# A change to a kernel

A Trainium2 kernel in Tile. Each change is traced through the code before it is run; then its result is given, and at the end why.

## The inputs

From the reference program:

~~~python
kernel_name = 'mk_conv_seq_d4_conv_nhwc256_015a15'
~~~

The reference program's inputs, by name, type and shape:

~~~text
x: float32 [4, 64, 256, 256]
L0_conv_z: float32 [1, 256, 33]
L0_conv_Xw1: float32 [33, 64]
L0_conv_Xb1: float32 [64]
L0_conv_Xw2: float32 [64, 64]
L0_conv_Xb2: float32 [64]
L0_conv_Xw3: float32 [64, 64]
L0_conv_Xb3: float32 [64]
L0_conv_Xwo: float32 [64, 64]
L0_conv_Xfreq: float32 [1, 64]
L0_conv_Yw1: float32 [33, 64]
L0_conv_Yb1: float32 [64]
L0_conv_Yw2: float32 [64, 64]
L0_conv_Yb2: float32 [64]
L0_conv_Yw3: float32 [64, 64]
L0_conv_Yb3: float32 [64]
L0_conv_Ywo: float32 [64, 64]
L0_conv_Yfreq: float32 [1, 64]
L0_conv_bias: float32 [64]
L1_conv_z: float32 [1, 256, 33]
L1_conv_Xw1: float32 [33, 64]
L1_conv_Xb1: float32 [64]
L1_conv_Xw2: float32 [64, 64]
L1_conv_Xb2: float32 [64]
L1_conv_Xw3: float32 [64, 64]
L1_conv_Xb3: float32 [64]
L1_conv_Xwo: float32 [64, 64]
L1_conv_Xfreq: float32 [1, 64]
L1_conv_Yw1: float32 [33, 64]
L1_conv_Yb1: float32 [64]
L1_conv_Yw2: float32 [64, 64]
L1_conv_Yb2: float32 [64]
L1_conv_Yw3: float32 [64, 64]
L1_conv_Yb3: float32 [64]
L1_conv_Ywo: float32 [64, 64]
L1_conv_Yfreq: float32 [1, 64]
L1_conv_bias: float32 [64]
L2_conv_v: float32 [2, 1, 1, 256, 256]
L2_conv_conv_w: float32 [2, 64, 64]
L2_conv_tau: float32 [2, 1, 1, 256, 256]
L3_conv_z: float32 [1, 256, 33]
L3_conv_Xw1: float32 [33, 64]
L3_conv_Xb1: float32 [64]
L3_conv_Xw2: float32 [64, 64]
L3_conv_Xb2: float32 [64]
L3_conv_Xw3: float32 [64, 64]
L3_conv_Xb3: float32 [64]
L3_conv_Xwo: float32 [64, 64]
L3_conv_Xfreq: float32 [1, 64]
L3_conv_Yw1: float32 [33, 64]
L3_conv_Yb1: float32 [64]
L3_conv_Yw2: float32 [64, 64]
L3_conv_Yb2: float32 [64]
L3_conv_Yw3: float32 [64, 64]
L3_conv_Yb3: float32 [64]
L3_conv_Ywo: float32 [64, 64]
L3_conv_Yfreq: float32 [1, 64]
L3_conv_bias: float32 [64]
~~~

## The kernel

This version passes the check below.

~~~python
import math
import numpy as np
import concourse.bass as bass
import concourse.tile as tile
from concourse import mybir
from concourse._compat import with_exitstack
F32 = mybir.dt.float32
F32R = mybir.dt.float32r
AF = mybir.ActivationFunctionType
ALU = mybir.AluOpType
PSUM = bass.MemoryType.PSUM
DRAM = bass.MemoryType.DRAM
B, C, S, EMB, ORD = 4, 64, 256, 33, 64
P = 128
ROW = S + P
GT = 8
BUFS = {"res": 1, "y": 3, "co": 2}
INV_2PI = float(np.float32(1.0 / (2.0 * math.pi)))
MAGIC = float(1.5 * 2.0**23)
C1 = 6.28125
C2 = 2028.0 / 2.0**20
C3 = float(np.float32(2.0 * math.pi - C1 - C2))
PI_IN = float(np.nextafter(np.float32(math.pi), np.float32(0)))
def ap(t, offset, dims):
    return bass.AP(tensor=t.tensor, offset=t.offset + offset, ap=dims)
@with_exitstack
def conv_seq_kernel(ctx, tc, x, fz, fw, bias, decay, haar, haar_row, factors, vt, taut, wmix, out):
    nc = tc.nc
    const = ctx.enter_context(tc.tile_pool(name="const", bufs=1))
    dram = ctx.enter_context(tc.tile_pool(name="dram", bufs=1, space=DRAM))
    hbt = const.tile([P, P], F32, name="hbt")
    hb = const.tile([P, P], F32R, name="hb")
    hrow = const.tile([P, 2, P], F32, name="hrow")
    nc.sync.dma_start(hbt, haar[0])
    nc.sync.dma_start(hrow, haar_row)
    hsinv, ident = hrow[:, 0, :], hrow[:, 1, :]
    wb = const.tile([P, 2, P], F32, name="wb")
    nc.vector.memset(wb, 0.0)
    for r in range(2):
        nc.sync.dma_start(wb[r * C : (r + 1) * C, r, :], wmix)
    bsb = const.tile([P, 3, C], F32, name="bsb")
    nc.sync.dma_start(bsb, ap(bias, 0, [[0, P], [C, 3], [1, C]]))
    scales = dram.tile([S // 4 // GT, P, 2, GT, 16], F32, name="scales")
    pads = [dram.tile([C, 2, ROW], F32, name=f"pad{layer}") for layer in range(3)]
    with tc.tile_pool(name="filt", bufs=2) as fp, tc.tile_pool(name="fps", bufs=4, space=PSUM) as fps:
        signs = fp.tile([P, P], F32, name="signs", bufs=1)
        nc.sync.dma_start(signs, haar[1])
        nc.scalar.copy(hb, signs)
        vts = fp.tile([P, 2, S // 4, 16], F32, name="vts", bufs=1)
        nc.scalar.dma_start(vts[:, 0], vt)
        nc.scalar.dma_start(vts[:, 1], taut)
        fac = fp.tile([P, 2, S // 4, 16], F32, name="fac", bufs=1)
        nc.scalar.dma_start(fac, factors)
        dsb = fp.tile([C, S], F32, name="dsb", bufs=1)
        nc.sync.dma_start(dsb, decay)
        zs, ws = [], []
        for layer in range(3):
            z = fp.tile([EMB, S + 2 * ORD], F32, name=f"z{layer}", tag="z", bufs=3)
            nc.sync.dma_start(z, fz[layer])
            w = fp.tile([ORD, 2, 3 * ORD + 4], F32, name=f"w{layer}", tag="w", bufs=3)
            nc.sync.dma_start(w, fw[layer])
            zs.append(z)
            ws.append(w)
        cur = {}
        both = [(layer, axis) for layer in range(3) for axis in range(2)]
        for step in range(3):
            for layer, axis in both:
                z, w = zs[layer], ws[layer]
                ps = fps.tile([ORD, S], F32, name=f"fp{step}_{layer}_{axis}", tag="fps")
                if step == 0:
                    nc.tensor.matmul(ps, z[:, S + axis * ORD : S + (axis + 1) * ORD], z[:, :S], start=True, stop=True)
                else:
                    nc.tensor.matmul(
                        ps, w[:, axis, (step - 1) * ORD : step * ORD], cur[layer, axis], start=True, stop=True
                    )
                par = 3 * ORD
                u = fp.tile([ORD, S], F32, name=f"u{step}_{layer}_{axis}", tag="u", bufs=3)
                nc.vector.tensor_scalar(
                    u, ps, w[:, axis, par + step : par + step + 1], w[:, axis, par + 3 : par + 4], ALU.add, ALU.mult
                )
                k = fp.tile([ORD, S], F32, name=f"k{step}_{layer}_{axis}", tag="k", bufs=3)
                nc.vector.tensor_scalar(k, u, INV_2PI, MAGIC, ALU.mult, ALU.add)
                nc.vector.tensor_scalar(k, k, -MAGIC, None, ALU.add)
                for c in (C1, C2, C3):
                    nc.vector.scalar_tensor_tensor(u, k, -c, u, ALU.mult, ALU.add)
                nc.vector.tensor_scalar(u, u, PI_IN, -PI_IN, ALU.min, ALU.max)
                h = fp.tile([ORD, S], F32, name=f"h{step}_{layer}_{axis}", tag="h", bufs=12)
                nc.scalar.activation(h, u, AF.Sin)
                cur[layer, axis] = h
        for layer, axis in both:
            w = ws[layer]
            ps = fps.tile([C, S], F32, name=f"fo_{layer}_{axis}", tag="fps")
            nc.tensor.matmul(ps, w[:, axis, 2 * ORD : 3 * ORD], cur[layer, axis], start=True, stop=True)
            f = fp.tile([C, ROW], F32, name=f"f_{layer}_{axis}", tag="f")
            nc.vector.memset(f[:, S:], 0.0)
            nc.vector.scalar_tensor_tensor(
                f[:, :S], ps, 1.0 / (2 * S) if axis == 0 else 1.0, dsb, ALU.mult, ALU.mult
            )
            nc.sync.dma_start(pads[layer][:, axis, :], f)
        for i in range(2):
            nc.vector.tensor_mul(vts[:, i], vts[:, i], fac[:, i])
            nc.sync.dma_start(
                scales[:, :, i].rearrange("n p g j -> p n (g j)"), vts[:, i].rearrange("p (n g) j -> p n (g j)", g=GT)
            )
    zpool = ctx.enter_context(tc.tile_pool(name="zpool", bufs=1))
    tp = ctx.enter_context(tc.tile_pool(name="toep", bufs=5))
    io = ctx.enter_context(tc.tile_pool(name="io", bufs=2))
    mx = ctx.enter_context(tc.tile_pool(name="mx", bufs=2))
    psm = ctx.enter_context(tc.tile_pool(name="psm", bufs=4, space=PSUM))
    psx = ctx.enter_context(tc.tile_pool(name="psx", bufs=2, space=PSUM))
    z = zpool.tile([P, 2, S, C], F32, name="z")
    sd = zpool.tile([P, 8, 2, 2, P], F32, name="sd")
    keep = [dram.tile([C, P, 2, 2, P], F32, name=f"keep{b}") for b in range(B)]
    coef = [dram.tile([2, C, P, S], F32, name=f"coef{b}") for b in range(B)]
    late = dram.tile([C, P, 2, S], F32, name="late")
    def toeplitz(layer, c, name):
        t = tp.tile([P, 2, S], F32, name=name, tag="toep")
        nc.sync.dma_start(t, ap(pads[layer], c * 2 * ROW, [[1, P], [ROW, 2], [1, S]]))
        return t
    def bank(name):
        return psm.tile([P, 2, S], F32, name=name, tag="mm")
    def contract(ps, src, t):
        for m in range(2):
            nc.tensor.matmul(ps[:, m, :], src[:, 0, m * P : (m + 1) * P], t[:, ::-1], start=True, stop=False)
            nc.tensor.matmul(ps[:, m, P:], src[:, 1, m * P : (m + 1) * P], t[:, : P - 1 : -1], start=False, stop=True)
    def first(b, st, key, layer, new):
        def run(c):
            s = st[c]
            ps = bank(f"p{new}_{b}_{c}")
            contract(ps, s[key], s[layer][:, 0, :])
            a = io.tile([P, 2, S], F32, name=f"{new}_{b}_{c}", tag="mid")
            nc.scalar.copy(a, ps)
            s[new] = a
        return run
    def second(b, st, key, layer, res, new, tag, ahead=None):
        def run(c):
            s = st[c]
            if ahead is not None:
                s[ahead] = toeplitz(ahead, c, f"t{ahead}_{b}_{c}")
            ps = bank(f"p{new}_{b}_{c}")
            contract(ps, s[key], s[layer][:, 1, :])
            y = io.tile([P, 2, S], F32, name=f"{new}_{b}_{c}", tag=tag, bufs=BUFS[tag])
            nc.vector.scalar_tensor_tensor(y, s[res], bsb[:, layer, c : c + 1], ps, ALU.mult, ALU.add)
            s[new] = y
        return run
    def butterfly(b):
        d = mx.tile([P, 2, C], F32, name=f"bfly_{b}", tag="mag")
        nc.vector.tensor_sub(d, z[:, :, 0, :], z[:, :, 1, :])
        nc.vector.tensor_add(z[:, :, 0, :], z[:, :, 0, :], z[:, :, 1, :])
        nc.vector.tensor_copy(z[:, :, 1, :], d)
    events = []
    def at(tick, place, run, unit):
        events.append((tick, place, len(events), run, unit))
    def stream(stages, ticks):
        for unit, tick in enumerate(ticks):
            for s, stage in enumerate(stages):
                if stage is not None:
                    at(tick + s, -s, stage, unit)
    def convolutions(b, ticks):
        st = {}
        def load(c):
            xt = io.tile([P, 2, S], F32, name=f"x_{b}_{c}", tag="in", bufs=4)
            nc.sync.dma_start(xt, x[b, c].rearrange("(k p) w -> p k w", p=P))
            st[c] = {"x": xt, 0: toeplitz(0, c, f"t0_{b}_{c}")}
        last_second = second(b, st, "a1", 1, "y0", "y1", "res")
        def pairs(c):
            last_second(c)
            v = st.pop(c)["y1"].rearrange("p k (w e) -> p k w e", e=2)
            t = sd[:, c % 8]
            nc.vector.tensor_add(t[:, :, 0, :], v[:, :, :, 0], v[:, :, :, 1])
            nc.vector.tensor_sub(t[:, :, 1, :], v[:, :, :, 0], v[:, :, :, 1])
            nc.scalar.dma_start(keep[b][c], t)
        def levels(steps):
            def run(n):
                t = sd[:, n % 2 * 4 : n % 2 * 4 + 4]
                for step in steps:
                    v = t[:, :, :, 0, :].rearrange("p c k (w e) -> p (c k) w e", e=2 * step)
                    even, odd = v[:, :, :, 0], v[:, :, :, step]
                    nc.vector.tensor_sub(odd, even, odd)
                    nc.vector.scalar_tensor_tensor(even, even, 2.0, odd, ALU.mult, ALU.subtract)
            return run
        def down(c):
            ps = bank(f"pz_{b}_{c}")
            flat = "p k w -> p (k w)"
            nc.tensor.matmul(
                ps.rearrange(flat), hbt, sd[:, c % 8].rearrange("p k e w -> p (k e w)"), start=True, stop=True
            )
            t = io.tile([P, 2, S], F32, name=f"co_{b}_{c}", tag="co", bufs=BUFS["co"])
            nc.scalar.copy(t, ps)
            nc.sync.dma_start(coef[b][:, c].rearrange("k p w -> p k w"), t)
        stream(
            [load, first(b, st, "x", 0, "a0"), second(b, st, "a0", 0, "x", "y0", "y", ahead=1), first(b, st, "y0", 1, "a1"), pairs],
            ticks,
        )
        for n in range(C // 4):
            end = ticks[4 * n + 3] + 4
            for s, steps in enumerate([(1,), (2, 4), (8, 16, 32, 64)]):
                at(end + 1 + s, 1, levels(steps), n)
            for j in range(4):
                at(end + 4 + j, 2, down, 4 * n + j)
        return ticks[-1] + 11
    def mixing(b, start, n_act):
        st = {}
        def load(g):
            f = mx.tile([P, 2, S], F32, name=f"f_{b}_{g}", tag="f", bufs=3)
            nc.sync.dma_start(f, coef[b].rearrange("k c p w -> (k c) p w")[:, 2 * g : 2 * g + 2])
            st[g] = {"f": f}
            if g % GT == 0:
                t = mx.tile([P, 2, GT, 16], F32, name=f"vt_{b}_{g}", tag="vt")
                nc.sync.dma_start(t, scales[g // GT])
                st["vt", g // GT] = t
        def scale(g, i):
            return st["vt", g // GT][:, i, g % GT, :]
        def over(g, i, n):
            return scale(g, i)[:, :n].unsqueeze(2).to_broadcast([P, n, C])
        def mix(g):
            f = st[g]["f"]
            ps = psx.tile([P, 2, 2, S], F32, name=f"px_{b}_{g}", tag="mix")
            for q in range(2):
                for h in range(2):
                    nc.tensor.matmul(
                        ps[:, h, q, :],
                        f[:, q, h * P : (h + 1) * P],
                        wb.rearrange("p r n -> p (r n)"),
                        start=True,
                        stop=True,
                    )
            if g == 0:
                one, two = ps[:, :, 0, :P], ps[:, :, 0, P:]
                d = mx.tile([P, 2, P], F32, name=f"d_{b}", tag="mag")
                nc.vector.tensor_copy(d, two)
                nc.vector.tensor_sub(two, one, d)
                nc.vector.tensor_add(one, one, d)
            f4 = mx.tile([P, 16, C], F32, name=f"f4_{b}_{g}", tag="f4")
            px = ps.rearrange("p h q (r i o) -> p (h q r i) o", r=2, i=2)
            n = 16 - n_act
            nc.vector.tensor_tensor(f4[:, :n], px[:, :n], over(g, 0, n), ALU.mult)
            for j in range(n, 16):
                nc.scalar.mul(f4[:, j], px[:, j], scale(g, 0)[:, j : j + 1])
            st[g]["f4"] = f4
        def shrink(g):
            f4 = st[g]["f4"]
            mag = mx.tile([P, 16, C], F32, name=f"mag_{b}_{g}", tag="mag")
            nc.scalar.activation(mag, f4, AF.Abs)
            nc.scalar.activation(f4, f4, AF.Sign)
            nc.vector.tensor_sub(mag, mag, over(g, 1, 16))
            st[g]["mag"] = mag
        def signed(g):
            mag = st[g]["mag"]
            nc.vector.scalar_tensor_tensor(mag, mag, 0.0, st[g]["f4"], ALU.max, ALU.mult)
        def add(g):
            parts = st.pop(g)["mag"].rearrange("p (h r i) o -> p h r i o", h=2, i=2)
            nc.vector.tensor_add(z[:, :, 4 * g : 4 * g + 4, :], parts[:, :, :, 0, :], parts[:, :, :, 1, :])
        for g in range(S // 4):
            at(start + g - 2, 0, load, g)
            for s, stage in enumerate([mix, shrink, signed, add]):
                at(start + g + s, -1 - s, stage, g)
    def inverse(b, start, put_off):
        st = {}
        def fetch(c):
            if c == 0:
                butterfly(b)
            r = mx.tile([P, 2, 2, P], F32, name=f"r_{b}_{c}", tag="f", bufs=3)
            nc.sync.dma_start(r, keep[b][c])
            a = mx.tile([P, 2, 2, P], F32, name=f"zc_{b}_{c}", tag="mag")
            nc.scalar.copy(a, z[:, :, :, c].rearrange("p h (i k) -> p h k i", k=2))
            st[c] = {"r": r, "z": a}
        def rows(c):
            a = st[c]["z"]
            ps = psm.tile([P, 2, 2, P], F32, name=f"pw_{b}_{c}", tag="mm")
            for m in range(2):
                nc.tensor.matmul(ps[:, m, 0, :], a[:, 0, m, :], hsinv, start=True, stop=True)
                nc.tensor.transpose(ps[:, m, 1, :], a[:, 1, m, :], ident)
            w = mx.tile([P, 2, 2, 2, P], F32R, name=f"w_{b}_{c}", tag="f4")
            nc.scalar.copy(w[:, 0], ps)
            nc.vector.tensor_tensor(w[:, 1], ps, w[:, 0].bitcast(F32), ALU.subtract)
            st[c]["w"] = w
            if not put_off:
                st[c][2] = toeplitz(2, c, f"t2_{b}_{c}")
        def cols(c):
            ps = psm.tile([P, 2, 2, P], F32, name=f"pu_{b}_{c}", tag="mm")
            flat = "p m e w -> p (m e w)"
            for i in range(2):
                nc.tensor.matmul(
                    ps.rearrange(flat), hb, st[c]["w"][:, i].rearrange(flat), start=(i == 0), stop=(i == 1)
                )
            t = io.tile([P, 2, 2, P], F32, name=f"t_{b}_{c}", tag="res", bufs=BUFS["res"])
            nc.vector.scalar_tensor_tensor(t, st[c]["r"], 0.5, ps, ALU.mult, ALU.add)
            u = io.tile([P, 2, S], F32, name=f"u_{b}_{c}", tag="y", bufs=BUFS["y"])
            v = u.rearrange("p m (w e) -> p m w e", e=2)
            nc.vector.tensor_add(v[:, :, :, 0], t[:, :, 0, :], t[:, :, 1, :])
            nc.vector.tensor_sub(v[:, :, :, 1], t[:, :, 0, :], t[:, :, 1, :])
            st[c]["u"] = u
        stages = [None, fetch, rows, cols]
        if put_off:
            stages.append(lambda c: nc.scalar.dma_start(late[c], st.pop(c)["u"]))
        else:
            stages += last(b, st)
        stream(stages, range(start - 1, start - 1 + C))
    def last(b, st):
        return [
            first(b, st, "u", 2, "a3"),
            second(b, st, "a3", 2, "u", "y3", "co"),
            lambda c: nc.scalar.dma_start(out[b, c].rearrange("(k p) w -> p k w", p=P), st.pop(c)["y3"]),
        ]
    def convolution(b, ticks):
        st = {}
        def load(c):
            u = io.tile([P, 2, S], F32, name=f"v_{b}_{c}", tag="in", bufs=4)
            nc.sync.dma_start(u, late[c])
            st[c] = {"u": u, 2: toeplitz(2, c, f"t2_{b}_{c}")}
        stream([load, *last(b, st)], ticks)
    def spread(begin, end, n=C):
        return [begin + i * (end - begin - 1) // (n - 1) for i in range(n)]
    groups = S // 4
    ready = convolutions(0, range(C))
    ahead = C
    start = ready + 3
    for b in range(B):
        mixing(b, start, 8 if b + 1 < B else 6)
        end = start + groups + 3
        if b + 1 < B:
            ticks = spread(ahead, end + 2)
            if b == B - 2:
                ticks = spread(ahead, end, 44) + spread(end, end + 49, 20)
            ready = convolutions(b + 1, ticks)
        else:
            convolution(b - 1, spread(start - 2, end + 2))
        inverse(b, end, put_off=b == B - 2)
        start = max(end + C, ready + 3)
        ahead = start - 3
    for _, _, _, stage, unit in sorted(events, key=lambda e: e[:3]):
        stage(unit)
def _haar_order():
    down = np.zeros((P, 2), np.int64)
    for q in range(2):
        down[0, q] = q
        n = 1
        while n < P:
            down[n : 2 * n, q] = 2 * n + q * n + np.arange(n)
            n *= 2
    local = np.zeros(P, np.int64)
    n = 1
    while n < P:
        length = P // n
        local[length // 2 :: length] = n + np.arange(n)
        n *= 2
    along = np.concatenate([local, P + np.arange(P)])
    return down.reshape(-1), along, local
def _haar_local():
    h = np.zeros((P, P))
    h[0] = 1.0 / 16.0
    n = 1
    while n < P:
        length = P // n
        for i in range(n):
            h[n + i, i * length : i * length + length // 2] = length**-0.5
            h[n + i, i * length + length // 2 : (i + 1) * length] = -(length**-0.5)
        n *= 2
    return h.astype(np.float32)
def _decay():
    t = np.linspace(0.0, 1.0, S)
    deltas = np.linspace(math.log(0.01) / 1.5, math.log(0.01) / 0.3, C)
    return np.exp(-t[None, :] * np.abs(deltas)[:, None]).astype(np.float32)[:, ::-1].copy()
def kernel(**inputs):
    import concourse.bacc as _bacc
    from concourse.bass_utils import run_bass_kernel_spmd as _run
    g = {k: np.asarray(v) for k, v in inputs.items()}
    def lay(a):
        return np.ascontiguousarray(a)
    layers = ("L0", "L1", "L3")
    fz, fw = [], []
    for n in layers:
        fz.append(np.concatenate([g[f"{n}_conv_z"][0, ::-1].T, g[f"{n}_conv_Xw1"], g[f"{n}_conv_Yw1"]], axis=1))
        axes = []
        for a in "XY":
            axes.append(
                np.concatenate(
                    [g[f"{n}_conv_{a}{w}"] for w in ("w2", "w3", "wo")]
                    + [g[f"{n}_conv_{a}{v}"].reshape(ORD, 1) for v in ("b1", "b2", "b3", "freq")],
                    axis=1,
                )
            )
        fw.append(np.stack(axes, axis=1))
    down, along, level = _haar_order()
    def coefficients(a):
        a = a.reshape(2, S, S)[:, down][:, :, along]
        return lay(a.reshape(2, S // 4, 4, 2, P).transpose(4, 1, 3, 2, 0).reshape(P, S // 4, 16))
    local = _haar_local()
    half = (local * np.where(np.arange(P) == 0, math.sqrt(2.0), 1.0)[:, None]).astype(np.float32)
    scaled = (half * np.float32(math.sqrt(0.5)))[level]
    rows = np.repeat(np.abs(local).max(axis=1), 2).reshape(1, S // 4, 1, 4, 1)
    factors = np.stack(
        [
            (rows * np.stack([first, np.full(P, second)], axis=1).reshape(P, 1, 2, 1, 1) * np.ones((1, 2))).reshape(
                P, S // 4, 16
            )
            for first, second in ((np.abs(scaled).max(axis=1), 0.5), (np.ones(P), math.sqrt(0.5)))
        ],
        axis=1,
    ).astype(np.float32)
    arrays = {
        "x": lay(g["x"]),
        "fz": lay(np.stack(fz)),
        "fw": lay(np.stack(fw)),
        "bias": lay(np.stack([g[f"{n}_conv_bias"] for n in layers])),
        "decay": _decay(),
        "haar": lay(np.stack([local.T, np.sign(local)])),
        "haar_row": lay(np.stack([scaled, np.eye(P, dtype=np.float32)], axis=1)),
        "factors": lay(factors),
        "vt": coefficients(g["L2_conv_v"]),
        "taut": coefficients(g["L2_conv_tau"]),
        "wmix": lay(g["L2_conv_conv_w"].transpose(2, 0, 1).reshape(C, 2 * C)),
    }
    nc = _bacc.Bacc("TRN2", target_bir_lowering=False, num_devices=1)
    args = [
        nc.dram_tensor(f"in_{n}", a.shape, mybir.dt.from_np(a.dtype), kind="ExternalInput").ap()
        for n, a in arrays.items()
    ]
    args.append(nc.dram_tensor("out_y", (B, C, S, S), F32, kind="ExternalOutput").ap())
    with tile.TileContext(nc) as tc:
        conv_seq_kernel(tc, *args)
    r = _run(nc, [{f"in_{n}": a for n, a in arrays.items()}], core_ids=[0])
    return r.results[0]["out_y"]
~~~

## The check

Each version is built for the chip and then run in the instruction-level simulator with its race detector on. The run must end, and the outputs must be finite and agree with the reference within bounds. A version can fail by a data race, a semaphore race, a deadlock, NaN or inf, wrong values, a read of memory that it has not written, or a refusal by the build. The simulator fills memory that was never written with NaN and refuses most reads of bytes that still belong to an earlier tile. Tile gives a tile its slot at its first write; tiles of one tag take their slots in the order in which the code first writes them, while other ready work may be reordered; a deadlock over slots is found when the kernel is built. The race detector takes semaphore waits and drains, with what follows from them, as order. Queue order serves between TensorE's matmuls and transposes, except in the row-tile case below; on another engine it does not order a compute instruction's write after an earlier compute instruction's read, whatever the distance. It also counts as data races, when nothing orders them, two engines on one PSUM bank and 32-partition quadrant, reads included; two matmuls from different row tiles of one tiling mode into one bank and quadrant; and two Pool instructions in which different Q7 cores both read or both write the same 16 partitions, the cores being counted from each operand's start partition. A wait on an engine's compute instruction covers its earlier compute instructions. Most reads of SBUF or PSUM bytes last written under another tensor's name are refused, padding included.

## Change 1, to the kernel above

~~~diff
--- before.py
+++ after.py
@@ -28,94 +28,91 @@
     nc = tc.nc
     const = ctx.enter_context(tc.tile_pool(name="const", bufs=1))
     dram = ctx.enter_context(tc.tile_pool(name="dram", bufs=1, space=DRAM))
-    hbt = const.tile([P, P], F32, name="hbt")
-    hb = const.tile([P, P], F32R, name="hb")
-    hrow = const.tile([P, 2, P], F32, name="hrow")
-    nc.sync.dma_start(hbt, haar[0])
-    nc.sync.dma_start(hrow, haar_row)
-    hsinv, ident = hrow[:, 0, :], hrow[:, 1, :]
-    wb = const.tile([P, 2, P], F32, name="wb")
-    nc.vector.memset(wb, 0.0)
-    for r in range(2):
-        nc.sync.dma_start(wb[r * C : (r + 1) * C, r, :], wmix)
-    bsb = const.tile([P, 3, C], F32, name="bsb")
-    nc.sync.dma_start(bsb, ap(bias, 0, [[0, P], [C, 3], [1, C]]))
-    scales = dram.tile([S // 4 // GT, P, 2, GT, 16], F32, name="scales")
-    pads = [dram.tile([C, 2, ROW], F32, name=f"pad{layer}") for layer in range(3)]
-    with tc.tile_pool(name="filt", bufs=2) as fp, tc.tile_pool(name="fps", bufs=4, space=PSUM) as fps:
-        signs = fp.tile([P, P], F32, name="signs", bufs=1)
-        nc.sync.dma_start(signs, haar[1])
-        nc.scalar.copy(hb, signs)
-        vts = fp.tile([P, 2, S // 4, 16], F32, name="vts", bufs=1)
-        nc.scalar.dma_start(vts[:, 0], vt)
-        nc.scalar.dma_start(vts[:, 1], taut)
-        fac = fp.tile([P, 2, S // 4, 16], F32, name="fac", bufs=1)
-        nc.scalar.dma_start(fac, factors)
-        dsb = fp.tile([C, S], F32, name="dsb", bufs=1)
-        nc.sync.dma_start(dsb, decay)
-        zs, ws = [], []
-        for layer in range(3):
-            z = fp.tile([EMB, S + 2 * ORD], F32, name=f"z{layer}", tag="z", bufs=3)
-            nc.sync.dma_start(z, fz[layer])
-            w = fp.tile([ORD, 2, 3 * ORD + 4], F32, name=f"w{layer}", tag="w", bufs=3)
-            nc.sync.dma_start(w, fw[layer])
-            zs.append(z)
-            ws.append(w)
-        cur = {}
-        both = [(layer, axis) for layer in range(3) for axis in range(2)]
-        for step in range(3):
-            for layer, axis in both:
-                z, w = zs[layer], ws[layer]
-                ps = fps.tile([ORD, S], F32, name=f"fp{step}_{layer}_{axis}", tag="fps")
-                if step == 0:
-                    nc.tensor.matmul(ps, z[:, S + axis * ORD : S + (axis + 1) * ORD], z[:, :S], start=True, stop=True)
-                else:
-                    nc.tensor.matmul(
-                        ps, w[:, axis, (step - 1) * ORD : step * ORD], cur[layer, axis], start=True, stop=True
-                    )
-                par = 3 * ORD
-                u = fp.tile([ORD, S], F32, name=f"u{step}_{layer}_{axis}", tag="u", bufs=3)
-                nc.vector.tensor_scalar(
-                    u, ps, w[:, axis, par + step : par + step + 1], w[:, axis, par + 3 : par + 4], ALU.add, ALU.mult
-                )
-                k = fp.tile([ORD, S], F32, name=f"k{step}_{layer}_{axis}", tag="k", bufs=3)
-                nc.vector.tensor_scalar(k, u, INV_2PI, MAGIC, ALU.mult, ALU.add)
-                nc.vector.tensor_scalar(k, k, -MAGIC, None, ALU.add)
-                for c in (C1, C2, C3):
-                    nc.vector.scalar_tensor_tensor(u, k, -c, u, ALU.mult, ALU.add)
-                nc.vector.tensor_scalar(u, u, PI_IN, -PI_IN, ALU.min, ALU.max)
-                h = fp.tile([ORD, S], F32, name=f"h{step}_{layer}_{axis}", tag="h", bufs=12)
-                nc.scalar.activation(h, u, AF.Sin)
-                cur[layer, axis] = h
-        for layer, axis in both:
-            w = ws[layer]
-            ps = fps.tile([C, S], F32, name=f"fo_{layer}_{axis}", tag="fps")
-            nc.tensor.matmul(ps, w[:, axis, 2 * ORD : 3 * ORD], cur[layer, axis], start=True, stop=True)
-            f = fp.tile([C, ROW], F32, name=f"f_{layer}_{axis}", tag="f")
-            nc.vector.memset(f[:, S:], 0.0)
-            nc.vector.scalar_tensor_tensor(
-                f[:, :S], ps, 1.0 / (2 * S) if axis == 0 else 1.0, dsb, ALU.mult, ALU.mult
-            )
-            nc.sync.dma_start(pads[layer][:, axis, :], f)
-        for i in range(2):
-            nc.vector.tensor_mul(vts[:, i], vts[:, i], fac[:, i])
-            nc.sync.dma_start(
-                scales[:, :, i].rearrange("n p g j -> p n (g j)"), vts[:, i].rearrange("p (n g) j -> p n (g j)", g=GT)
-            )
     zpool = ctx.enter_context(tc.tile_pool(name="zpool", bufs=1))
     tp = ctx.enter_context(tc.tile_pool(name="toep", bufs=5))
     io = ctx.enter_context(tc.tile_pool(name="io", bufs=2))
     mx = ctx.enter_context(tc.tile_pool(name="mx", bufs=2))
     psm = ctx.enter_context(tc.tile_pool(name="psm", bufs=4, space=PSUM))
     psx = ctx.enter_context(tc.tile_pool(name="psx", bufs=2, space=PSUM))
+    hbt = const.tile([P, P], F32, name="hbt")
+    hb = const.tile([P, P], F32R, name="hb")
+    hrow = const.tile([P, 2, P], F32, name="hrow")
+    hsinv, ident = hrow[:, 0, :], hrow[:, 1, :]
+    wb = const.tile([P, 2, P], F32, name="wb")
+    bsb = const.tile([P, 3, C], F32, name="bsb")
     z = zpool.tile([P, 2, S, C], F32, name="z")
     sd = zpool.tile([P, 8, 2, 2, P], F32, name="sd")
     keep = [dram.tile([C, P, 2, 2, P], F32, name=f"keep{b}") for b in range(B)]
     coef = [dram.tile([2, C, P, S], F32, name=f"coef{b}") for b in range(B)]
+    scales = dram.tile([S // 4 // GT, P, 2, GT, 16], F32, name="scales")
+    pads = [dram.tile([2, C, ROW], F32, name=f"pad{layer}") for layer in range(3)]
     late = dram.tile([C, P, 2, S], F32, name="late")
+    room = z.rearrange("p h r c -> p (h r c)")
+    free = [0]
+    def part(n, parts=P):
+        free[0] += n
+        return room[:parts, free[0] - n : free[0]]
+    dsb = part(S + 1)
+    def filters(layer, queue):
+        fz_sb, fw_sb = part(S + P, EMB), part(3 * P + 4)
+        par = 3 * P
+        st = {}
+        def load():
+            nc.sync.dma_start(fz_sb, fz[layer])
+            queue.dma_start(fw_sb, fw[layer])
+        def begin(n):
+            ps = bank(f"fp{layer}_{n}").rearrange("p m s -> p (m s)")[:, :S]
+            if n == 0:
+                nc.tensor.matmul(ps, fz_sb[:, S:], fz_sb[:, :S], start=True, stop=True)
+            else:
+                nc.tensor.matmul(ps, fw_sb[:, (n - 1) * P : n * P], st["h"], start=True, stop=True)
+            u, k = st["u"], st["k"] = part(S), part(S)
+            nc.vector.tensor_scalar(
+                u, ps, fw_sb[:, par + n : par + n + 1], fw_sb[:, par + 3 : par + 4], ALU.add, ALU.mult
+            )
+            nc.vector.tensor_scalar(k, u, INV_2PI, MAGIC, ALU.mult, ALU.add)
+            nc.vector.tensor_scalar(k, k, -MAGIC, None, ALU.add)
+        def finish(n):
+            u, k, h = st["u"], st["k"], part(S)
+            for c in (C1, C2, C3):
+                nc.vector.scalar_tensor_tensor(u, k, -c, u, ALU.mult, ALU.add)
+            nc.vector.tensor_scalar(u, u, PI_IN, -PI_IN, ALU.min, ALU.max)
+            nc.scalar.activation(h, u, AF.Sin)
+            st["h"] = h
+        def end():
+            ps = bank(f"fo{layer}").rearrange("p m s -> p (m s)")[:, :S]
+            nc.tensor.matmul(ps, fw_sb[:, 2 * P : 3 * P], st["h"], start=True, stop=True)
+            f = part(ROW)
+            nc.vector.memset(f[:, S:], 0.0)
+            nc.vector.scalar_tensor_tensor(f[:, :S], ps, dsb[:, S:], dsb[:, :S], ALU.mult, ALU.mult)
+            nc.sync.dma_start(pads[layer].rearrange("a c t -> (a c) t"), f)
+        steps = [(lambda n=n, do=do: do(n)) for n in range(3) for do in (begin, finish)]
+        return [load, *steps, end]
+    def constants():
+        signs = part(P)
+        nc.sync.dma_start(bsb, ap(bias, 0, [[0, P], [C, 3], [1, C]]))
+        nc.sync.dma_start(hbt, haar[0])
+        nc.sync.dma_start(signs, haar[1])
+        nc.sync.dma_start(hrow, haar_row)
+        nc.vector.memset(wb, 0.0)
+        for r in range(2):
+            nc.sync.dma_start(wb[r * C : (r + 1) * C, r, :], wmix)
+        nc.scalar.copy(hb, signs)
+    def tables():
+        vts, fac = (part(2 * 16 * S // 4).rearrange("p (i g k) -> p i g k", i=2, k=16) for _ in range(2))
+        def load():
+            nc.sync.dma_start(vts[:, 0], vt)
+            nc.sync.dma_start(vts[:, 1], taut)
+            nc.sync.dma_start(fac, factors)
+        def scale(i):
+            nc.vector.tensor_mul(vts[:, i], vts[:, i], fac[:, i])
+            nc.sync.dma_start(
+                scales[:, :, i].rearrange("n p g j -> p n (g j)"), vts[:, i].rearrange("p (n g) j -> p n (g j)", g=GT)
+            )
+        return [load, lambda: scale(0), lambda: scale(1)]
     def toeplitz(layer, c, name):
         t = tp.tile([P, 2, S], F32, name=name, tag="toep")
-        nc.sync.dma_start(t, ap(pads[layer], c * 2 * ROW, [[1, P], [ROW, 2], [1, S]]))
+        nc.sync.dma_start(t, ap(pads[layer], c * ROW, [[1, P], [C * ROW, 2], [1, S]]))
         return t
     def bank(name):
         return psm.tile([P, 2, S], F32, name=name, tag="mm")
@@ -312,6 +309,15 @@
         stream([load, *last(b, st)], ticks)
     def spread(begin, end, n=C):
         return [begin + i * (end - begin - 1) // (n - 1) for i in range(n)]
+    one, two, three = filters(0, nc.scalar), filters(1, nc.scalar), filters(2, nc.sync)
+    one[0]()
+    nc.sync.dma_start(dsb, decay)
+    two[0]()
+    for do in (one[1], one[2], two[1], one[3], one[4], two[2], one[5], one[6], two[3], one[7], *two[4:]):
+        do()
+    for tick, do in enumerate([constants, None, None, *three, *tables()], 4):
+        if do is not None:
+            at(tick, 3, lambda unit, do=do: do(), 0)
     groups = S // 4
     ready = convolutions(0, range(C))
     ahead = C
@@ -361,7 +367,9 @@
 def _decay():
     t = np.linspace(0.0, 1.0, S)
     deltas = np.linspace(math.log(0.01) / 1.5, math.log(0.01) / 0.3, C)
-    return np.exp(-t[None, :] * np.abs(deltas)[:, None]).astype(np.float32)[:, ::-1].copy()
+    d = np.exp(-t[None, :] * np.abs(deltas)[:, None]).astype(np.float32)[:, ::-1]
+    scale = np.repeat(np.array([1.0 / (2 * S), 1.0], np.float32), C)
+    return np.concatenate([np.tile(d, (2, 1)), scale[:, None]], axis=1)
 def kernel(**inputs):
     import concourse.bacc as _bacc
     from concourse.bass_utils import run_bass_kernel_spmd as _run
@@ -372,16 +380,13 @@
     fz, fw = [], []
     for n in layers:
         fz.append(np.concatenate([g[f"{n}_conv_z"][0, ::-1].T, g[f"{n}_conv_Xw1"], g[f"{n}_conv_Yw1"]], axis=1))
-        axes = []
-        for a in "XY":
-            axes.append(
-                np.concatenate(
-                    [g[f"{n}_conv_{a}{w}"] for w in ("w2", "w3", "wo")]
-                    + [g[f"{n}_conv_{a}{v}"].reshape(ORD, 1) for v in ("b1", "b2", "b3", "freq")],
-                    axis=1,
-                )
-            )
-        fw.append(np.stack(axes, axis=1))
+        w = np.zeros((2, ORD, 3 * P + 4), np.float32)
+        for i, a in enumerate("XY"):
+            for k, name in enumerate(("w2", "w3", "wo")):
+                w[i, :, k * P + i * ORD : k * P + (i + 1) * ORD] = g[f"{n}_conv_{a}{name}"]
+            for k, name in enumerate(("b1", "b2", "b3", "freq")):
+                w[i, :, 3 * P + k] = g[f"{n}_conv_{a}{name}"].reshape(ORD)
+        fw.append(w.reshape(P, 3 * P + 4))
     down, along, level = _haar_order()
     def coefficients(a):
         a = a.reshape(2, S, S)[:, down][:, :, along]
~~~

### Trace

1. Hunks in order.
 - The `fp`/`fps` pools and the whole filter preamble go, with the early loads of `hbt`, `hrow`, `wb`, `bsb`.
 - Constant tiles are still named; `pads` become `[2, C, ROW]`; `room` is a flat view of `z`, and `part(n)` carves scratch from it.
 - `filters` and `tables` return lists of closures and `constants` is a single one; filter PSUM now comes from `bank()` (tag "mm").
 - `toeplitz` uses offset `c * ROW` and axis step `C * ROW`.
 - Before the schedule, filters 0 and 1 are run directly; `constants`, filter 2 and `tables` are queued as events from tick 4, place 3.
 - `_decay` returns [128, 257]; `fw` becomes block-diagonal [128, 388] per layer.

2. Scratch size. `z` has 2*256*64 = 32768 floats per partition. `dsb` takes 257. Each filter takes 384 + 388, then three steps of 3*256 = 2304, then 384: 3460, so 10380 for three. `constants` takes 128 and `tables` 2*2048 = 4096. The total is 14861, inside the row. Each `part` advances `free[0]`, so no two parts overlap.

3. Does the scratch in `z` collide with its real use? The first real write is `add` of `mixing(0, ...)`. `ready` is 63 + 11 = 74, `start` is 77, so `add` for g=0 is at tick 80. The last scratch event is the second `scale` at tick 4 + 3 + 8 + 2 = 17. All accesses are to the one tensor `z`, so Tile orders the overwrite after the reads. `add` over g = 0..63 writes every row before `butterfly` reads. No trouble there.

4. PSUM. `bank` is [P, 2, 256] fp32, 2 KiB, one bank; `psm` has 4 and `psx` has 2 tiles of 4 KiB, 2 banks each: 8 in all. The old `fps` no longer competes. Each filter bank has one matmul of 256 columns and one VectorE reader right after it, so slots come free in order.

5. Filter arithmetic. `fz_sb[:, S:]` is [33, 128] with Xw1 then Yw1, and `fz_sb[:, :S]` is [33, 256]; the output is [128, 256], X on partitions 0-63 and Y on 64-127. In `fw`, row i*64.. and column k*128 + i*64.. hold the weight, the rest is zero, so the two axes stay apart. `par` = 384 matches the columns `3 * P + k`. In `end`, `dsb[:, S:]` is a [128, 1] scalar, 1/512 on the first 64 partitions and 1 on the rest, which matches `1.0 / (2 * S) if axis == 0 else 1.0`. One tensor input comes from PSUM (`ps`), the other from SBUF; the Trainium skill's PSUM page allows one PSUM tensor input on VectorE.

6. `decay` dtype: `d` is float32 and `scale` is float32, so the concatenation stays float32, [128, 257], as `dsb` is.

7. `toeplitz` addressing: element (p, a, s) is c*384 + p + a*64*384 + s. The `pads` row order is `(a c)`, so a*24576 + c*384 is right; p + s is at most 382, below 384.

8. The order of the direct calls. `one` is load, b0, f0, b1, f1, b2, f2, end. The list runs `one[1], one[2], two[1], one[3], one[4], two[2], one[5], one[6], two[3], one[7]`, then `two[4:]`. Within each filter the order is ascending, so `st["u"]`, `st["k"]` and `st["h"]` hold the right parts. `pads[0]` and `pads[1]` are written before any event is traced. `dsb` is loaded before `one[7]`. That much holds.

9. Now the moved constants: who writes `bsb`, `hbt`, `hb`, `hrow`, `wb` before the first read? Their only writers are in `constants`, which `enumerate([constants, None, None, *three, *tables()], 4)` places at tick 4, and `at(tick, 3, ...)` puts last within it.
 - `hbt` is read by `down`, first at tick `end + 4` = (3 + 4) + 4 = 11. Later than 4.
 - `wb` is read by `mix` at tick 77; `hrow` and `hb` only in `inverse`. Later.
 - `bsb` is read by `second`. For `convolutions(0, range(C))`, `stream` does `at(tick + s, -s, stage, unit)`; the stage list is `load` (s=0), `first` (1), `second` (2), `first` (3), `pairs` (4).

10. Run the early ticks. Tick 0: `load(0)`. Tick 1: `first(0)`, `load(1)`. Tick 2, place -2: `second` for c=0 executes `nc.vector.scalar_tensor_tensor(y, s[res], bsb[:, layer, c : c + 1], ps, ...)` with layer 0, column 0. Tick 3: the same with c=1. Tick 4: `pairs(0)` at place -4 reads `bsb[:, 1, 0:1]`, `second` reads column 2 at place -2, and only then, at place 3, `nc.sync.dma_start(bsb, ...)` is issued.

11. Could anything still put the load first? The final loop is `sorted(events, key=lambda e: e[:3])` and calls the stages in that order; tick 2 precedes tick 4. The direct calls before it contain no `constants`. In the old code `bsb` was loaded at the top of the kernel; that load is removed and nothing replaces it ahead of tick 2. Tile derives dependencies from traced order, so the later DMA can only become a write after these reads. The reads therefore find no writer, and the tile has no first write to give it its slot.

12. Remaining events: filter 2 loads at tick 7 and ends at tick 14; `toeplitz(2, ...)` is first wanted in the last stage of `inverse(0)`, well past tick 140. `scales` is ready by tick 17, first read at tick 75. `scale(i)` works on `vts` loaded at tick 15.

13. Weighing. The arithmetic, the scratch and the PSUM use hold. The certain fault is `bsb`, read at ticks 2, 3 and 4 before its only write, on every schedule. It should first show as a read of memory never written. Were that read let through, NaN fill would carry NaN into `y0` and the outputs; a refusal by the builder because the tile has no slot is the other possible form. The forecast is the unwritten read.

Verdict before the run: it reads memory that it has not written, or goes out of bounds (chance of passing: 4 in 100).

### Result

The version read memory that it had not written, or went out of bounds.

~~~text
RuntimeError: Attempt to read data for sbuf tensor bsb_82 (id: 10) accessed memory that's uninitialized
~~~

## Trying a fix

The order found in steps 9 to 11 holds: the tensor in the message, `bsb_82` (id 10), is the tile `bsb`, read by `second` from tick 2, while `constants` first writes it at tick 4. The load must be traced before the events; the other loads of `constants` precede their readers and stay.

~~~diff
--- before.py
+++ after.py
@@ -91,5 +91,4 @@
     def constants():
         signs = part(P)
-        nc.sync.dma_start(bsb, ap(bias, 0, [[0, P], [C, 3], [1, C]]))
         nc.sync.dma_start(hbt, haar[0])
         nc.sync.dma_start(signs, haar[1])
@@ -314,4 +313,5 @@
     nc.sync.dma_start(dsb, decay)
     two[0]()
+    nc.sync.dma_start(bsb, ap(bias, 0, [[0, P], [C, 3], [1, C]]))
     for do in (one[1], one[2], two[1], one[3], one[4], two[2], one[5], one[6], two[3], one[7], *two[4:]):
         do()
~~~

The whole of `bsb` is written before the event loop starts, so every `second` has a writer to wait for. No tile or byte of space is added: 14861 of the 32768 floats of `z` remain in use as scratch. `hbt` is still loaded at tick 4 and read at 11. What remains is a fault hidden behind the first read, most likely in the scratch views of `z` or the merged filters; their arithmetic recounts cleanly, so a pass is expected. Chance of passing: 91 in 100.

The patched version passed the check.

The run confirms that the early load closes the unwritten read and that nothing behind it fails the check; the patched version was not run on a chip. The patch cures the fault: the reads now have a real writer. It gives up only the late place of the `bsb` load, which is again issued before the events. The rest of `constants` stays at tick 4, as the change wanted.

## Why change 1 failed

Tile takes dependencies from the traced order: a read waits for a write traced before it, and a load traced later follows the read. The message shows a read of `bsb` that found nothing written; the order of the read and the load comes from the code. Before the change, the load at the top of the kernel preceded every reader. A chip would be harmed as well, since the first bias scalars would be whatever SBUF held (not run).

The trace in hindsight. Steps 9 to 11 decide it. Step 11 is false in "the tile has no first write to give it its slot": the load in `constants`, traced at tick 4, is its write, and the message shows that the build got through. That settles the doubt in step 13 about a builder refusal. Step 12 is false in "first wanted in the last stage of `inverse(0)`": `rows`, third of seven stages, issues it at 143 + 2 = tick 145, still after the filter ends at tick 14. The sums 3460 and 14861 recount correctly, and the patched version passed with the scratch, the PSUM use and the filters as the change wrote them.

To carry over. When a constant's load moves into a tick-scheduled list, check that it is traced before the earliest stage that reads it, by tick, then place, then the order of the `at` calls, for every such constant separately.
